# A change to a kernel

A Trainium2 kernel in raw Bass. Each change is traced through the code before it is run; then its result is given, and at the end why.

## The inputs

From the reference program:

~~~python
kernel_name = 'mk_conv_preact_d2_conv_nhwc768_r4_aff2fd'
~~~

The reference program's inputs, by name, type and shape:

~~~text
x: float32 [1, 16, 16, 192]
L0_conv_wq: float32 [192, 192]
L0_conv_bq: float32 [192]
L0_conv_wk: float32 [192, 192]
L0_conv_bk: float32 [192]
L0_conv_wv: float32 [192, 192]
L0_conv_bv: float32 [192]
L0_conv_wo: float32 [192, 192]
L0_conv_bo: float32 [192]
L0_conv_rel_pos_h: float32 [31, 16]
L0_conv_rel_pos_w: float32 [31, 16]
L1_conv_W_qkv: float32 [576, 192]
L1_conv_b_qkv: float32 [576]
L1_conv_A_q: float32 [4, 192]
L1_conv_B_q: float32 [192, 4]
L1_conv_A_v: float32 [4, 192]
L1_conv_B_v: float32 [192, 4]
L1_conv_rel_h: float32 [31, 16]
L1_conv_rel_w: float32 [31, 16]
L1_conv_W_proj: float32 [192, 192]
L1_conv_b_proj: float32 [192]
~~~

## The kernel

This version passes the check below. Parts that the changes do not touch are left out, as marked.

~~~python
from contextlib import ExitStack
import concourse.bass as bass
from concourse import mybir
F32 = mybir.dt.float32
F32R = mybir.dt.float32r
ALU = mybir.AluOpType
ACT = mybir.ActivationFunctionType
AX = mybir.AxisListType
LAYERS = 2
P = 128
HW = 16
T = HW * HW
TT = T // P
C = 192
CH = 96
NC = C // CH
NH = 12
D = C // NH
G4 = 4
NG = NH // G4
PAIRS = NH // 2
GROUP = C // 32
R = 2 * HW - 1
RANK = 4
EPS = 1e-5
# ... lines 26 to 33 stand in the diff
            return ctx.enter_context(nc.sbuf_tensor(name, shape, dt))
        def sem(name):
            return ctx.enter_context(nc.semaphore(name))
# ... lines 37 to 43 stand in the diff
        onehot = sb("onehot", [P, HW, HW])
        head_mask = sb("head_mask", [P, G4])
        pick_q = sb("pick_q", [P, G4, P], F32R)
        pick_k = sb("pick_k", [P, G4, 64], F32R)
        pick_rh = sb("pick_rh", [P, G4, P], F32R)
# ... lines 49 to 68 stand in the diff
        warm = sb("warm", [1, 1])
        gmean = sb("gmean", [CH, LAYERS, NC])
        ev = sb("ev", [CH, LAYERS, NC])
        vare = sb("vare", [CH, LAYERS, NC])
        rstd = sb("rstd", [CH, LAYERS, NC])
        xn = sb("xn", [CH + 1, NC, T])
        zq = sb("zq", [P, NG, T], F32R)
        zk = sb("zk", [P, NG, T], F32R)
        va = sb("va", [P, TT, NH, VW])
        rr_hi = sb("rr_hi", [P, NG, T], F32R)
        rr_lo = sb("rr_lo", [P, NG, T], F32R)
        qs = sb("qs", [P, NH, T], F32R)
        ks = sb("ks", [P, NH, T], F32R)
        nm = sb("nm", [P, PAIRS, 2, TT])
        nmhl = sb("nmhl", [P, PAIRS, TT, 2, 2], F32R)
        nmt = sb("nmt", [4, PAIRS, T], F32R)
        pt = sb("pt", [P, PAIRS, 2, TT, T])
        ot = sb("ot", [P, NG, T])
        rinv = sb("rinv", [P, NG, TT, G4])
        on = sb("on", [P, TT, C])
# ... lines 89 to 119 stand in the diff
        K_BANK = [0, 1, 2, 3, 0, 1]
        Q_BANK = [2, 3, 7, 4, 5, 6]
        S_BANK = [0, 1]
        ST_BANK = [2, 4]
# ... lines 124 to 164 stand in the diff
            sp.wait_ge(stored, 16)
        def rel_src(which, half):
            v = ps[0:64, REL_BANK + 2 * which + half, 0:8 * NG * HW]
            if which == 0:
                return v.rearrange("p (h g w) -> p g h w", g=NG, w=HW)
            return v.rearrange("p (w g h) -> p g h w", g=NG, h=HW)
        def rel_dst(tile, which, half):
            v = tile[64 * which:64 * which + 64, :, :].rearrange("p g (h w) -> p g h w", w=HW)
            return v[:, :, 8 * half:8 * half + 8, :] if which == 0 else v[:, :, :, 8 * half:8 * half + 8]
        def chunk_rows(which, g):
            m = 64 * (g + NG * which)
            return ps[m % P:m % P + 64, m // P, 0:T]
        @block.gpsimd
        def _(pool):
            def inverse_deviation(l):
                pool.wait_ge(var_sb, l + 1)
                pool.tensor_tensor(rstd[:, l, :], vare[:, l, :], pow_exp[:, :],
                                   ALU.pow).then_inc(rstd_sb, 1)
            pool.memset(ident[:, :], 0.0).then_inc(zeroed, 1)
            pool.wait_ge(zeroed, 1)
# ... lines 185 to 218 stand in the diff
            inverse_deviation(1)
        @block.scalar
# ... lines 221 to 236 stand in the diff
            copy(ident_r[:, :], ident[:, :]).then_inc(made_ident_r, 1)
# ... lines 238 to 254 stand in the diff
                act.wait_ge(ksel_ps, PAIRS * l + p + 1)
                copy(ks[0:64, 2 * p:2 * p + 2, :].rearrange("p a t -> p (a t)"),
                     ps[0:64, K_BANK[p], :]).then_inc(ks_act, 1)
            def query_tiles(l, p):
                act.wait_ge(qsel_ps, PAIRS * l + p + 1)
                copy(qs[:, 2 * p:2 * p + 2, :].rearrange("p a t -> p (a t)"),
                     ps[:, Q_BANK[p], :]).then_inc(qs_act, 1)
            def max_rows(l, p):
                act.wait_ge(nmt_ps, PAIRS * l + p + 1)
                copy(nmt[:, p, :], ps[0:4, NM_BANK, 0:T]).then_inc(nmt_sb, 1)
            def probabilities(l, p):
                act.wait_ge(st_ps, PAIRS * l + p + 1)
                act.activation(pt[:, p, :, :, :].rearrange("p a k t -> p a (k t)"),
                               ps[:, ST_BANK[p % 2]:ST_BANK[p % 2] + 2, :], ACT.Exp,
# ... lines 269 to 281 stand in the diff
                        copy((zq, zk)[which][0:64, g, :], chunk_rows(which, g)).then_inc(z_hi, 1)
                    if l == 0:
                        key_onehots(2 * which)
                        key_onehots(2 * which + 1)
                for which in range(2):
                    for half in range(2):
                        act.wait_ge(rel_ps, 4 * l + 2 * which + half + 1)
                        copy(rel_dst(rr_hi, which, half), rel_src(which, half)).then_inc(rr_hi_sb, 1)
                    if which == 0:
                        key_tiles(l, 0)
                        key_tiles(l, 2)
# ... lines 293 to 299 left out
                    if p == 0:
                        max_rows(l, 1)
                    probabilities(l, p)
                    if p + 2 < PAIRS:
                        max_rows(l, p + 2)
                for kc in range(2):
                    act.wait_ge(ont_ps, 2 * l + kc + 1)
                    copy(ont[0:ON_ROWS[kc], kc, :],
                         ps[0:ON_ROWS[kc], ONT_BANK[kc], 0:T]).then_inc(ont_sb, 1)
            act.wait_ge(y_ps, NC + 1)
            copy(res[:, 0, :], ps[:, Y_BANK, 0:C]).then_inc(res_act, 1)
# ... lines 311 to 318 stand in the diff
            dve.memset(pick_rl[:, :, 0:96].bitcast(F32), 0.0).then_inc(pick_zero, 1)
            dve.wait_ge(made_ident, 1)
            dve.tensor_reduce(head_mask[:, :], ident[:, :].rearrange("p (s j c) -> p j s c", s=2, j=G4),
                              AX.XY, ALU.add).then_inc(made_mask, 1)
            dve.wait_ge(made_gavg, 1)
            dve.tensor_tensor(gdev[:, :], ident[0:CH, 0:CH], gavg[:, :], ALU.subtract).then_inc(made_gdev, 1)
            def key_tiles(l, p):
                dve.wait_ge(ksel_ps, PAIRS * l + p + 1)
                dve.tensor_copy(ks[0:64, 2 * p:2 * p + 2, :].rearrange("p a t -> p (a t)"),
                                ps[0:64, K_BANK[p], :]).then_inc(ks_dve, 1)
            def normalise(l, g):
                dve.wait_ge(oq_ps, NG * l + g + 1)
                q = ps[:, O_BANK[g], T:2 * T].rearrange("p (t j d) -> p t j d", t=TT, j=G4)
                dve.reciprocal(rinv[:, g, :, :], q[:, :, :, D]).then_inc(ri_sb, 1)
                dve.wait_ge(ri_sb, NG * l + g + 1)
                dve.tensor_tensor(
                    on[:, :, 64 * g:64 * g + 64].rearrange("p t (j d) -> p t j d", d=D), q[:, :, :, 0:D],
                    rinv[:, g, :, :].unsqueeze(3).to_broadcast([P, TT, G4, D]), ALU.mult).then_inc(on_sb, 1)
            def query_tiles(l, p):
                dve.wait_ge(qsel_ps, PAIRS * l + p + 1)
                dve.tensor_copy(qs[:, 2 * p:2 * p + 2, :].rearrange("p a t -> p (a t)"),
                                ps[:, Q_BANK[p], :]).then_inc(qs_dve, 1)
            def maxima(l, p):
                for a in range(2):
                    dve.wait_ge(s_ps, NH * l + 2 * p + a + 1)
                    dve.tensor_reduce(nm[:, p, a, :], ps[:, S_BANK[a], :].rearrange("p (t k) -> p t k", k=T),
                                      AX.X, ALU.max, negate=True).then_inc(max_sb, 1)
                by_tile = nm[:, p, :, :].rearrange("p a t -> p t a")
                dve.wait_ge(max_sb, NH * l + 2 * p + 2)
                dve.tensor_copy(nmhl[:, p, :, :, 0], by_tile).then_inc(nm_hi, 1)
                dve.wait_ge(nm_hi, PAIRS * l + p + 1)
                dve.tensor_tensor(nmhl[:, p, :, :, 1], by_tile, nmhl[:, p, :, :, 0].bitcast(F32),
                                  ALU.subtract).then_inc(nm_lo, 1)
            def out_columns(l, n):
# ... lines 353 to 362 stand in the diff
                dve.wait_ge(bn, 4 * l + 4)
                dve.wait_ge(gn_ps, 2 * l + 1)
                for ic in range(NC):
                    dev = ps[0:CH, GN_BANK[l], 2 + ic:3 + ic]
                    dve.scalar_tensor_tensor(out=ev[:, l, ic:ic + 1], in0=dev, scalar=dev,
                                             in1=mv[:, l, ic, 1:2],
                                             op0=ALU.mult, op1=ALU.add).then_inc(ev_sb, 1)
                dve.tensor_copy(gmean[:, l, :], ps[0:CH, GN_BANK[l], 0:2]).then_inc(mean_sb, 1)
                dve.wait_ge(gn_ps, 2 * l + 2)
# ... lines 372 to 386 stand in the diff
                    for k in range(LAYERS):
                        dve.wait_ge(rello_sb, k + 1)
                        for part, half in enumerate((rel_hi, rel_lo)):
                            dve.tensor_tensor(
                                table[k][:, part, :, :, :].rearrange("p s r j -> p (s r) j"),
                                half[:, k, :].bitcast(F32).unsqueeze(2).to_broadcast([P, 2 * R, G4]),
                                head_mask[:, :].unsqueeze(1).to_broadcast([P, 2 * R, G4]),
                                ALU.mult).then_inc(tab_sb, 1)
                for which in range(2):
                    for g in range(NG):
                        z = (zq, zk)[which]
                        dve.wait_ge(z_hi, 6 * l + NG * which + g + 1)
                        dve.tensor_tensor(z[64:P, g, :], chunk_rows(which, g), z[0:64, g, :].bitcast(F32),
                                          ALU.subtract).then_inc(z_lo, 1)
                dve.wait_ge(v_ps, l + 1)
                dve.tensor_copy(va[:, :, :, 0:D], ps[:, V_BANK, 0:TT * C].rearrange(
                    "p (t h d) -> p t h d", t=TT, d=D)).then_inc(v_sb, 1)
                for which in range(2):
                    for half in range(2):
                        n = 4 * l + 2 * which + half + 1
                        dve.wait_ge(rr_hi_sb, n)
                        dve.tensor_tensor(rel_dst(rr_lo, which, half), rel_src(which, half),
                                          rel_dst(rr_hi, which, half).bitcast(F32),
                                          ALU.subtract).then_inc(rr_lo_sb, 1)
                    if which == 0:
                        key_tiles(l, 1)
                    else:
                        key_tiles(l, 3)
                        key_tiles(l, 5)
                query_tiles(l, 1)
# ... lines 417 to 437 stand in the diff
            dve.tensor_copy(res[:, 1, :], ps[:, Y_BANK + 1, 0:C]).then_inc(res_dve, 1)
        @block.tensor
        def _(pe):
            mm = pe.matmul
            def keep_busy(l, n):
# ... lines 443 to 464 stand in the diff
                pe.wait_ge(made_gdev, 1)
                mm(ps[0:CH, GN_BANK[l], 0:2], gavg[:, :], mv[:, l, :, 0], start=True, stop=True)
                mm(ps[0:CH, GN_BANK[l], 2:4], gdev[:, :], mv[:, l, :, 0], start=True,
                   stop=True).then_inc(gn_ps, 1)
            def group_variance(l):
# ... lines 470 to 478 stand in the diff
                else:
                    pe.wait_ge(ks_dve, len(K_DVE) * l + K_DVE.index(p) + 1)
            def queries_out(l, p):
                if p in Q_ACT:
                    pe.wait_ge(qs_act, len(Q_ACT) * l + Q_ACT.index(p) + 1)
                else:
                    pe.wait_ge(qs_dve, len(Q_DVE) * l + Q_DVE.index(p) + 1)
            def query_rows(l, p):
                if Q_BANK[p] < 4:
                    keys_out(l, K_BANK.index(Q_BANK[p]))
                else:
                    pe.wait_ge(rr_lo_sb, 4 * l + 4)
                for a in range(2):
                    h = 2 * p + a
                    mm(ps[:, Q_BANK[p], a * T:(a + 1) * T], pick_q[:, h % G4, :], zq[:, h // G4, :],
                       start=(a == 0), stop=False, skip_group_check=True)
            def relative_rows(l, p):
                for part, (pick, rr, split) in enumerate(((pick_rh, rr_hi, rr_hi_sb), (pick_rl, rr_lo, rr_lo_sb))):
                    pe.wait_ge(split, 4 * l + 4)
                    for a in range(2):
                        h = 2 * p + a
                        last = mm(ps[:, Q_BANK[p], a * T:(a + 1) * T], pick[:, h % G4, :], rr[:, h // G4, :],
                                  start=False, stop=(part == 1), skip_group_check=True)
                last.then_inc(qsel_ps, 1)
# ... lines 503 to 505 left out
            def scores(l, p):
# ... lines 507 to 511 left out
                for a in range(2):
                    if p >= 1:
                        pe.wait_ge(max_sb, NH * l + 2 * p + a - 1)
                    for t in range(TT):
                        last = mm(ps[:, S_BANK[a], t * T:(t + 1) * T],
                                  qs[:, 2 * p + a, t * P:(t + 1) * P], ks[:, 2 * p + a, :],
                                  start=True, stop=True)
                    last.then_inc(s_ps, 1)
            def scores_t(l, p):
# ... lines 521 to 526 left out
                for a in range(2):
                    for t in range(TT):
                        mm(ps[:, ST_BANK[p % 2] + a, t * T:(t + 1) * T],
                           ks[:, 2 * p + a, t * P:(t + 1) * P], qs[:, 2 * p + a, :],
                           start=(t == 0), stop=False, skip_group_check=True)
            def turn_max(l, p):
# ... lines 533 to 537 left out
                pe.wait_ge(nm_lo, PAIRS * l + p + 1)
                for t in range(TT):
                    last = mm(ps[0:4, NM_BANK, t * P:(t + 1) * P],
                              nmhl[:, p, t, :, :].rearrange("p a s -> p (a s)"), ident_r[:, :],
                              start=True, stop=True)
                last.then_inc(nmt_ps, 1)
            def add_max(l, p):
                if l == 0 and p == 0:
                    pe.wait_ge(made_ones4, 1)
                pe.wait_ge(nmt_sb, PAIRS * l + p + 1)
                for a in range(2):
                    for t in range(TT):
                        last = mm(ps[:, ST_BANK[p % 2] + a, t * T:(t + 1) * T], ones4[:, a, :], nmt[:, p, :],
                                  start=False, stop=True, skip_group_check=True)
                last.then_inc(st_ps, 1)
            def probs_v(l, n):
                g, heads = ((0, (0, 1, 2, 3)), (1, (0, 1, 2, 3)), (2, (0, 1)), (2, (2, 3)))[n]
                if n == 0:
                    queries_out(l, Q_BANK.index(O_BANK[0]))
                    pe.wait_ge(v_sb, l + 1)
                    pe.wait_ge(made_va, 1)
                elif n == 1:
                    pe.wait_ge(on_sb, NG * l + 1)
                elif n == 2:
                    pe.wait_ge(max_sb, NH * l + NH)
                pe.wait_ge(p_sb, PAIRS * l + (2, 4, 5, 6)[n])
                for t in range(TT):
                    for j in heads:
                        last = mm(ps[32 * j:32 * j + 32, O_BANK[g], 0:T], va[:, t, G4 * g + j, :],
                                  pt[:, 2 * g + j // 2, j % 2, t, :], start=(t == 0), stop=(t == TT - 1))
                last.then_inc(o_ps, 1)
            def turn_out(l, g):
                pe.wait_ge(ot_sb, 4 * l + (1, 2, 4)[g])
                for t in range(TT):
                    last = pe.transpose(ps[:, O_BANK[g], T + t * P:T + (t + 1) * P],
                                        ot[:, g, t * P:(t + 1) * P], ident[:, :])
                last.then_inc(oq_ps, 1)
            def turn_on(l, kc):
                pe.wait_ge(on_sb, NG * l + 2 + kc)
                for t in range(TT):
                    last = pe.transpose(ps[0:ON_ROWS[kc], ONT_BANK[kc], t * P:(t + 1) * P],
                                        on[:, t, kc * P:kc * P + ON_ROWS[kc]], ident[:, :])
# ... lines 580 to 595 stand in the diff
                if l == 0:
                    return mm(ps[0:CH, Y_BANK + m, 0:T], wout[0][0:k, kc, m * CH:(m + 1) * CH],
# ... lines 598 to 681 stand in the diff
                        if which == 0:
                            moving = zq[:, :, i * HW:(i + 1) * HW]
                        else:
                            moving = zq[:, :, :].rearrange("p g (h w) -> p g h w", w=HW)[:, :, :, i]
                        b, c = REL_BANK + 2 * which + i // 8, (i % 8) * NG * HW
                        for part in range(2):
                            last = mm(ps[0:64, b, c:c + NG * HW],
                                      table[l][:, part, which, HW - 1 - i:2 * HW - 1 - i, :].rearrange(
                                          "p r j -> p (r j)"), moving, start=(part == 0), stop=(part == 1))
                        if i % 8 == 7:
                            last.then_inc(rel_ps, 1)
                    for p in ((0, 1, 2), (3, 4, 5))[which]:
                        if p == 0:
                            pe.wait_ge(made_pick, 2)
# ... lines 696 to 699 left out
                        for a in range(2):
                            h = 2 * p + a
                            last = mm(ps[0:64, K_BANK[p], a * T:(a + 1) * T], pick_k[:, h % G4, :],
                                      zk[:, h // G4, :], start=True, stop=True)
                        last.then_inc(ksel_ps, 1)
                pe.wait_ge(pick_zero, 4)
                pe.wait_ge(made_pick, 6)
# ... lines 707 to 721 left out
                for p in range(PAIRS):
                    if p + 1 < PAIRS:
                        scores_t(l, p + 1)
                    if p + 3 < PAIRS:
                        scores(l, p + 3)
                    if p + 2 < PAIRS:
                        turn_max(l, p + 2)
                    if p + 1 < PAIRS:
                        add_max(l, p + 1)
                    if p in (2, 4):
                        probs_v(l, p // 2 - 1)
                    if p == 5:
# ... lines 734 to 753 stand in the diff
                turn_on(l, 1)
# ... lines 755 to 773 stand in the diff
    attention_layers(nc, *args)
    r = _run(nc, [arrays], core_ids=[0])
    return r.results[0]["out_0_dram"]
~~~

## The check

Each version is built for the chip and then run in the instruction-level simulator with its race detector on. The run must end, and the outputs must be finite and agree with the reference within bounds. A version can fail by a data race, a semaphore race, a deadlock, NaN or inf, wrong values, a read of memory that it has not written, or a refusal by the build. The simulator fills memory that was never written with NaN and refuses most reads of bytes that still belong to an earlier tile. The race detector takes semaphore waits and drains, with what follows from them, as order. Queue order serves between TensorE's matmuls and transposes, except in the row-tile case below; on another engine it does not order a compute instruction's write after an earlier compute instruction's read, whatever the distance. It also counts as data races, when nothing orders them, two engines on one PSUM bank and 32-partition quadrant, reads included; two matmuls from different row tiles of one tiling mode into one bank and quadrant; and two Pool instructions in which different Q7 cores both read or both write the same 16 partitions, the cores being counted from each operand's start partition. A wait on an engine's compute instruction covers its earlier compute instructions. Most reads of SBUF or PSUM bytes last written under another tensor's name are refused, padding included.

## Change 1, to the kernel above

~~~diff
--- before.py
+++ after.py
@@ -26,8 +26,7 @@
 SCALE = [float(D) ** 0.5, float(D) ** -0.5]
 LORA_SCALE = 1.0 / RANK
 VW = 32
-def attention_layers(nc, x, wq, bq, wk, bk, wv, bv, wo, bo, rel_h0, rel_w0,
-                     w_qkv, b_qkv, a_q, b_q, a_v, b_v, rel_h1, rel_w1, w_proj, b_proj, out):
+def attention_layers(nc, x, w_in0, w_out0, w_in1, w_out1, lora, rel, out):
     ctx = ExitStack()
     with ctx:
         def sb(name, shape, dt=F32):
@@ -37,7 +36,6 @@
         ident = sb("ident", [P, P])
         ident_r = sb("ident_r", [P, P], F32R)
         busy = sb("busy", [P, T], mybir.dt.bfloat16)
-        anti = sb("anti", [R, R])
         gavg = sb("gavg", [CH, CH])
         gdev = sb("gdev", [CH, CH])
         pow_exp = sb("pow_exp", [CH, NC])
@@ -49,20 +47,13 @@
         pick_rl = sb("pick_rl", [P, G4, P], F32R)
         ones4_raw = sb("ones4_raw", [4, 2, P])
         ones4 = sb("ones4", [4, 2, P], F32R)
-        wqk = [sb(f"wqk{l}", [CH + 1, NC, 2 * C]) for l in range(LAYERS)]
-        wvv = [sb(f"wvv{l}", [CH + 1, NC, C]) for l in range(LAYERS)]
+        win = [sb(f"win{l}", [CH + 1, NC, 3 * C]) for l in range(LAYERS)]
         wout = [sb(f"wout{l}", [P, 2, C]) for l in range(LAYERS)]
-        wraw = sb("wraw", [CH, 6, C])
-        wpraw = sb("wpraw", [CH, NC, C])
-        lora_a = sb("lora_a", [RANK, 2, C])
-        lora_b = sb("lora_b", [CH, 2, NC, RANK])
-        lora_bt = sb("lora_bt", [RANK, 2, C])
-        rel_raw = sb("rel_raw", [R, 4, D])
-        rel_rep = sb("rel_rep", [R, 4, 8, D])
+        lora_ab = sb("lora_ab", [RANK, 4, C])
+        rel_raw = sb("rel_raw", [P, LAYERS, 2 * R])
         rel_hi = sb("rel_hi", [P, LAYERS, 2 * R], F32R)
         rel_lo = sb("rel_lo", [P, LAYERS, 2 * R], F32R)
         table = [sb(f"table{l}", [P, 2, 2, R, G4], F32R) for l in range(LAYERS)]
-        xin = sb("xin", [P, TT, C])
         xt = [sb(f"xt{l}", [CH, NC, T]) for l in range(LAYERS)]
         stats = sb("stats", [CH, LAYERS, NC, 6])
         mv = sb("mv", [CH, LAYERS, NC, 2])
@@ -89,31 +80,29 @@
         ont = sb("ont", [P, 2, T])
         res = sb("res", [P, TT, C])
         ps = ctx.enter_context(nc.psum_tensor("ps", [P, 8, 512], F32))
-        ld_x, ld_wqk, ld_wv, ld_rel, ld_wo, ld_qkv = (sem(n) for n in (
-            "ld_x", "ld_wqk", "ld_wv", "ld_rel", "ld_wo", "ld_qkv"))
-        ld_b1, ld_lora, ld_proj, ld_bproj, stored = (sem(n) for n in (
-            "ld_b1", "ld_lora", "ld_proj", "ld_bproj", "stored"))
-        zeroed, made_ident, made_anti, made_gavg, made_ones4, made_xones, made_va = (sem(n) for n in (
-            "zeroed", "made_ident", "made_anti", "made_gavg", "made_ones4", "made_xones", "made_va"))
-        made_gdev, made_mask, made_pick, made_rep = (sem(n) for n in (
-            "made_gdev", "made_mask", "made_pick", "made_rep"))
+        ld_x, ld_rel, ld_lora, stored = (sem(n) for n in ("ld_x", "ld_rel", "ld_lora", "stored"))
+        ld_win = [sem(f"ld_win{l}") for l in range(LAYERS)]
+        ld_wout = [sem(f"ld_wout{l}") for l in range(LAYERS)]
+        zeroed, made_ident, made_gavg, made_ones4, made_ones, made_va = (sem(n) for n in (
+            "zeroed", "made_ident", "made_gavg", "made_ones4", "made_ones", "made_va"))
+        made_gdev, made_mask, made_pick = (sem(n) for n in ("made_gdev", "made_mask", "made_pick"))
         pick_zero, made_keys, made_ident_r, made_busy = (sem(n) for n in (
             "pick_zero", "made_keys", "made_ident_r", "made_busy"))
-        (xt_ps, tab_ps, gn_ps, qk_ps, v_ps, rel_ps, ksel_ps, qsel_ps, s_ps, st_ps, nmt_ps, o_ps,
-         oq_ps, ont_ps, y_ps, bt_ps, wt_ps, wpt_ps) = (sem(n) for n in (
-            "xt_ps", "tab_ps", "gn_ps", "qk_ps", "v_ps", "rel_ps", "ksel_ps", "qsel_ps", "s_ps",
-            "st_ps", "nmt_ps", "o_ps", "oq_ps", "ont_ps", "y_ps", "bt_ps", "wt_ps", "wpt_ps"))
+        (gn_ps, qk_ps, v_ps, rel_ps, ksel_ps, qsel_ps, s_ps, st_ps, nmt_ps, o_ps, oq_ps, ont_ps,
+         y_ps, lora_ps) = (sem(n) for n in (
+            "gn_ps", "qk_ps", "v_ps", "rel_ps", "ksel_ps", "qsel_ps", "s_ps", "st_ps", "nmt_ps",
+            "o_ps", "oq_ps", "ont_ps", "y_ps", "lora_ps"))
         (warmed, xt_sb, relhi_sb, z_hi, rr_hi_sb, ks_act, qs_act, nmt_sb, p_sb, ont_sb,
-         wv_sb, wpt_sb, res_act) = (sem(n) for n in (
+         res_act) = (sem(n) for n in (
             "warmed", "xt_sb", "relhi_sb", "z_hi", "rr_hi_sb", "ks_act", "qs_act", "nmt_sb", "p_sb",
-            "ont_sb", "wv_sb", "wpt_sb", "res_act"))
+            "ont_sb", "res_act"))
         (rello_sb, tab_sb, bn, var_sb, ev_sb, mean_sb, xn_sb, z_lo, v_sb, rr_lo_sb, ks_dve, qs_dve,
-         max_sb, nm_hi, nm_lo, ot_sb, ri_sb, on_sb, bt_sb, wt_sb, res_dve) = (sem(n) for n in (
+         max_sb, nm_hi, nm_lo, ot_sb, ri_sb, on_sb, wl_sb, res_dve) = (sem(n) for n in (
             "rello_sb", "tab_sb", "bn", "var_sb", "ev_sb", "mean_sb", "xn_sb", "z_lo", "v_sb",
             "rr_lo_sb", "ks_dve", "qs_dve", "max_sb", "nm_hi", "nm_lo", "ot_sb", "ri_sb", "on_sb",
-            "bt_sb", "wt_sb", "res_dve"))
+            "wl_sb", "res_dve"))
         rstd_sb = sem("rstd_sb")
-        X_BANK = [[0, 1], [2, 3]]
+        X_BANK = [2, 3]
         GN_BANK, VAR_BANK = [4, 5], [5, 0]
         V_BANK = 3
         REL_BANK = 4
@@ -124,41 +113,25 @@
         O_BANK, NM_BANK = [6, 6, 1], 7
         ONT_BANK = [7, 4]
         Y_BANK = 2
-        BT_BANK, WQK_BANK, WV_BANK, WP_BANK = 0, 0, 6, 7
-        BUSY_BEFORE_QK = [4, 34]
+        LORA_BANK = 6
+        BUSY_AT_START, BUSY_BEFORE_VARIANCE, BUSY_BEFORE_QK = 29, [6, 0], [13, 28]
         BUSY_BANK = [7, 4]
         K_ACT, K_DVE = (0, 2, 4), (1, 3, 5)
         Q_ACT, Q_DVE = (0, 2, 3, 4, 5), (1,)
         ON_ROWS = [P, C - P]
-        tokens = x.rearrange("b h w c -> (b h w) c").rearrange("(t p) c -> p t c", p=P)
         out_tokens = out.rearrange("b h w c -> (b h w) c").rearrange("(t p) c -> p t c", p=P)
-        def row(v):
-            return v.rearrange("(a n) -> a n", a=1)
-        def chunks(w):
-            return w.rearrange("(k p) n -> p k n", p=CH)
         block = ctx.enter_context(nc.Block())
         @block.sync
         def _(sp):
-            sp.dma_start(xin[:, :, :], tokens).then_inc(ld_x, 16)
-            for n, rel in enumerate((rel_h0, rel_w0, rel_h1, rel_w1)):
-                sp.dma_start(rel_raw[:, n, :], rel).then_inc(ld_rel, 16)
-            sp.dma_start(wqk[0][0:CH, :, 0:C], chunks(wq)).then_inc(ld_wqk, 16)
-            sp.dma_start(wqk[0][0:CH, :, C:2 * C], chunks(wk)).then_inc(ld_wqk, 16)
-            sp.dma_start(wqk[0][CH:CH + 1, 0, 0:C], row(bq)).then_inc(ld_wqk, 16)
-            sp.dma_start(wqk[0][CH:CH + 1, 0, C:2 * C], row(bk)).then_inc(ld_wqk, 16)
-            sp.dma_start(wvv[0][0:CH, :, :], chunks(wv)).then_inc(ld_wv, 16)
-            sp.dma_start(wvv[0][CH:CH + 1, 0, :], row(bv)).then_inc(ld_wv, 16)
-            sp.dma_start(wraw[:, :, :], chunks(w_qkv)).then_inc(ld_qkv, 16)
-            for s, (a, b) in enumerate(((a_q, b_q), (a_v, b_v))):
-                sp.dma_start(lora_a[:, s, :], a).then_inc(ld_lora, 16)
-                sp.dma_start(lora_b[:, s, :, :], chunks(b)).then_inc(ld_lora, 16)
-            sp.dma_start(wout[0][:, 0, :], wo[0:P, :]).then_inc(ld_wo, 16)
-            sp.dma_start(wout[0][0:C - P, 1, :], wo[P:C, :]).then_inc(ld_wo, 16)
-            sp.dma_start(wout[0][C - P:C - P + 1, 1, :], row(bo)).then_inc(ld_wo, 16)
-            sp.dma_start(wpraw[:, :, :], chunks(w_proj)).then_inc(ld_proj, 16)
-            sp.dma_start(wqk[1][CH:CH + 1, 0, :], row(b_qkv)[:, 0:2 * C]).then_inc(ld_b1, 16)
-            sp.dma_start(wvv[1][CH:CH + 1, 0, :], row(b_qkv)[:, 2 * C:3 * C]).then_inc(ld_b1, 16)
-            sp.dma_start(wout[1][C - P:C - P + 1, 1, :], row(b_proj)).then_inc(ld_bproj, 16)
+            sp.dma_start(xt[0][:, :, :], x.rearrange("(k p) t -> p k t", p=CH)).then_inc(ld_x, 16)
+            sp.dma_start(rel_raw[:, :, :], rel).then_inc(ld_rel, 16)
+            for l, (w_in, w_out) in enumerate(((w_in0, w_out0), (w_in1, w_out1))):
+                sp.dma_start(win[l][:, 0, :], w_in[0:CH + 1, :]).then_inc(ld_win[l], 16)
+                sp.dma_start(win[l][0:CH, 1, :], w_in[CH + 1:C + 1, :]).then_inc(ld_win[l], 16)
+                if l == 0:
+                    sp.dma_start(lora_ab[:, :, :], lora).then_inc(ld_lora, 16)
+                sp.dma_start(wout[l][:, 0, :], w_out[0:P, :]).then_inc(ld_wout[l], 16)
+                sp.dma_start(wout[l][0:C - P + 1, 1, :], w_out[P:C + 1, :]).then_inc(ld_wout[l], 16)
             sp.wait_ge(res_act, 1)
             sp.wait_ge(res_dve, 1)
             sp.dma_start(out_tokens, res[:, :, :]).then_inc(stored, 16)
@@ -185,34 +158,31 @@
             pool.affine_select(out=ident[:, :], in_=ident[:, :], compare_op=ALU.not_equal, fill=1.0,
                                base=0, pattern=[[-1, P]], channel_multiplier=1).then_inc(made_ident, 1)
             pool.memset(gavg[:, :], 1.0 / GROUP).then_inc(zeroed, 1)
-            pool.memset(anti[:, :], 0.0).then_inc(zeroed, 1)
-            pool.wait_ge(zeroed, 3)
-            pool.affine_select(out=anti[:, :], in_=anti[:, :], compare_op=ALU.not_equal, fill=1.0,
-                               base=-(R - 1), pattern=[[1, R]], channel_multiplier=1).then_inc(made_anti, 1)
+            pool.wait_ge(zeroed, 2)
             gv = gavg[:, :].rearrange("p (g k) -> p g k", k=GROUP)
             pool.affine_select(out=gv, in_=gv, compare_op=ALU.is_ge, fill=0.0, base=0,
                                pattern=[[-GROUP, CH // GROUP], [0, GROUP]],
                                channel_multiplier=1).then_inc(zeroed, 1)
-            pool.wait_ge(zeroed, 4)
+            pool.wait_ge(zeroed, 3)
             pool.affine_select(out=gv, in_=gv, compare_op=ALU.is_ge, fill=0.0, base=GROUP - 1,
                                pattern=[[GROUP, CH // GROUP], [0, GROUP]],
                                channel_multiplier=-1).then_inc(made_gavg, 1)
             pool.memset(pow_exp[:, :], -0.5).then_inc(zeroed, 1)
             pool.memset(onehot[:, :, :], 0.0).then_inc(zeroed, 1)
             for n, steps in enumerate(([-1, 0], [0, -1], [-1, 0], [0, -1])):
-                pool.wait_ge(zeroed, 6 + n)
+                pool.wait_ge(zeroed, 5 + n)
                 pool.affine_select(out=onehot[:, :, :], in_=onehot[:, :, :], compare_op=ALU.not_equal,
                                    fill=1.0, base=-(64 + D * n), pattern=[[s_, HW] for s_ in steps],
                                    channel_multiplier=1).then_inc(zeroed, 1)
             inverse_deviation(0)
             pool.memset(va[:, :, :, D:VW], 0.0).then_inc(zeroed, 1)
             pool.memset(ones4_raw[:, :, :], 1.0).then_inc(zeroed, 1)
-            pool.wait_ge(zeroed, 12)
+            pool.wait_ge(zeroed, 11)
             pool.memset(va[:, :, :, D:D + 1], 1.0).then_inc(made_va, 1)
             pool.affine_select(out=ones4_raw[:, :, :], in_=ones4_raw[:, :, :],
                                compare_op=ALU.is_ge, fill=0.0, base=0, pattern=[[-2, 2], [0, P]],
                                channel_multiplier=1).then_inc(zeroed, 1)
-            pool.wait_ge(zeroed, 13)
+            pool.wait_ge(zeroed, 12)
             pool.affine_select(out=ones4[:, :, :], in_=ones4_raw[:, :, :],
                                compare_op=ALU.is_ge, fill=0.0, base=1, pattern=[[2, 2], [0, P]],
                                channel_multiplier=-1).then_inc(made_ones4, 1)
@@ -221,16 +191,11 @@
         def _(act):
             def copy(dst, src, scale=1.0):
                 return act.activation(dst, src, ACT.Copy, scale=scale)
-            def layer_input(l):
+            def layer_input():
                 for ic in range(NC):
-                    act.wait_ge(bn, 4 * l + ic + 1)
-                    copy(xt[l][:, ic, :], ps[0:CH, X_BANK[l][ic], 0:T]).then_inc(xt_sb, 1)
+                    act.wait_ge(bn, 4 + ic + 1)
+                    copy(xt[1][:, ic, :], ps[0:CH, X_BANK[ic], 0:T]).then_inc(xt_sb, 1)
             act.activation(warm[:, :], nc.const_aps.scalar_like(0.0, warm[:, :]), ACT.Exp).then_inc(warmed, 1)
-            layer_input(0)
-            act.wait_ge(ld_rel, 64)
-            for n in range(4):
-                copy(rel_rep[:, n, :, :],
-                     rel_raw[:, n, :].unsqueeze(1).to_broadcast([R, 8, D])).then_inc(made_rep, 1)
             act.wait_ge(made_ident, 1)
             by_head = ident[:, :].rearrange("p (s j c) -> p j s c", s=2, j=G4)
             by_pos = ident[:, :].rearrange("p (k j) -> p j k", j=G4)
@@ -238,17 +203,16 @@
             for n in range(2):
                 copy(pick_k[:, :, :].rearrange("p j (s r c) -> p r j s c", s=2, r=2)[:, n],
                      by_head).then_inc(made_pick, 1)
-            act.wait_ge(tab_ps, 1)
+            act.wait_ge(ld_rel, 16)
             for l in range(LAYERS):
-                copy(rel_hi[:, l, :], ps[:, 3, l * 2 * R:(l + 1) * 2 * R],
-                     scale=1.0 / SCALE[l]).then_inc(relhi_sb, 1)
+                copy(rel_hi[:, l, :], rel_raw[:, l, :], scale=1.0 / SCALE[l]).then_inc(relhi_sb, 1)
             for n in range(2):
                 copy(pick_q[:, :, 0:64].rearrange("p j (r s c) -> p r j s c", s=2, r=2)[:, n],
                      by_head).then_inc(made_pick, 1)
             copy(pick_rh[:, :, 64:96], by_pos).then_inc(made_pick, 1)
             copy(pick_rl[:, :, 96:128], by_pos).then_inc(made_pick, 1)
             def key_onehots(n):
-                act.wait_ge(zeroed, 10)
+                act.wait_ge(zeroed, 9)
                 copy(ks[64:P, 3 * n:3 * n + 3, :], onehot[64:P, :, :].rearrange("p a b -> p (a b)")
                      .unsqueeze(1).to_broadcast([64, 3, T])).then_inc(made_keys, 1)
             def key_tiles(l, p):
@@ -269,13 +233,7 @@
                                scale=SCALE[l]).then_inc(p_sb, 1)
             for l in range(LAYERS):
                 if l == 1:
-                    layer_input(1)
-                    act.wait_ge(wt_ps, 3)
-                    copy(wvv[1][0:CH, :, :].rearrange("p k n -> p (k n)"),
-                         ps[0:CH, WV_BANK, 0:2 * C]).then_inc(wv_sb, 1)
-                    act.wait_ge(wpt_ps, 1)
-                    copy(wout[1][:, 0, :], ps[:, WP_BANK, 0:C]).then_inc(wpt_sb, 1)
-                    copy(wout[1][0:C - P, 1, :], ps[0:C - P, WP_BANK, C:2 * C]).then_inc(wpt_sb, 1)
+                    layer_input()
                 for which in range(2):
                     for g in range(NG):
                         act.wait_ge(qk_ps, 3 * l + (64 * (g + NG * which)) // P + 1)
@@ -311,8 +269,8 @@
         @block.vector
         def _(dve):
             dve.memset(busy[:, :], 0.0).then_inc(made_busy, 1)
-            dve.memset(xn[CH:CH + 1, 0, :], 1.0).then_inc(made_xones, 1)
-            dve.memset(ont[C - P:C - P + 1, 1, :], 1.0).then_inc(made_xones, 1)
+            dve.memset(xn[CH:CH + 1, 0, :], 1.0).then_inc(made_ones, 1)
+            dve.memset(ont[C - P:C - P + 1, 1, :], 1.0).then_inc(made_ones, 1)
             dve.memset(pick_q[:, :, 64:P].bitcast(F32), 0.0).then_inc(pick_zero, 1)
             dve.memset(pick_rh[:, :, 0:64].bitcast(F32), 0.0).then_inc(pick_zero, 1)
             dve.memset(pick_rh[:, :, 96:P].bitcast(F32), 0.0).then_inc(pick_zero, 1)
@@ -353,10 +311,22 @@
                 g, r0, r1 = ((0, 0, P), (1, 0, P), (2, 0, 64), (2, 64, P))[n]
                 dve.wait_ge(o_ps, 4 * l + n + 1)
                 dve.tensor_copy(ot[r0:r1, g, :], ps[r0:r1, O_BANK[g], 0:T]).then_inc(ot_sb, 1)
+            def lora(s):
+                dve.wait_ge(ld_win[1], 32)
+                dve.wait_ge(lora_ps, s + 1)
+                cols = win[1][0:CH, :, 2 * s * C:(2 * s + 1) * C]
+                dve.scalar_tensor_tensor(
+                    out=cols, in0=ps[0:CH, LORA_BANK + s, 0:2 * C].rearrange("p (k n) -> p k n", k=NC),
+                    scalar=LORA_SCALE, in1=cols, op0=ALU.mult, op1=ALU.add).then_inc(wl_sb, 1)
             for l in range(LAYERS):
                 for ic in range(NC):
-                    dve.wait_ge((xt_ps, y_ps)[l], ic + 1)
-                    dve.bn_stats(stats[:, l, ic, :], ps[0:CH, X_BANK[l][ic], 0:T]).then_inc(bn, 1)
+                    if l == 0:
+                        dve.wait_ge(ld_x, 16)
+                        source = xt[0][:, ic, :]
+                    else:
+                        dve.wait_ge(y_ps, ic + 1)
+                        source = ps[0:CH, X_BANK[ic], 0:T]
+                    dve.bn_stats(stats[:, l, ic, :], source).then_inc(bn, 1)
                 for ic in range(NC):
                     dve.wait_ge(bn, 4 * l + ic + 1)
                     dve.bn_aggr(mv[:, l, ic, :], stats[:, l, ic, :]).then_inc(bn, 1)
@@ -372,15 +342,20 @@
                 dve.tensor_scalar(vare[:, l, :], ps[0:CH, VAR_BANK[l], 0:2], EPS, None,
                                   ALU.add).then_inc(var_sb, 1)
                 dve.wait_ge(mean_sb, l + 1)
-                dve.wait_ge(xt_sb, NC * l + NC)
+                if l == 1:
+                    dve.wait_ge(xt_sb, NC)
+                if l == 1:
+                    lora(0)
                 dve.wait_ge(rstd_sb, l + 1)
                 for ic in range(NC):
                     dve.tensor_scalar(xn[0:CH, ic, :], xt[l][:, ic, :], gmean[:, l, ic:ic + 1],
                                       rstd[:, l, ic:ic + 1], ALU.subtract, ALU.mult).then_inc(xn_sb, 1)
+                if l == 1:
+                    lora(1)
                 if l == 0:
                     dve.wait_ge(relhi_sb, LAYERS)
                     for k in range(LAYERS):
-                        dve.scalar_tensor_tensor(out=rel_lo[:, k, :], in0=ps[:, 3, k * 2 * R:(k + 1) * 2 * R],
+                        dve.scalar_tensor_tensor(out=rel_lo[:, k, :], in0=rel_raw[:, k, :],
                                                  scalar=1.0 / SCALE[k], in1=rel_hi[:, k, :].bitcast(F32),
                                                  op0=ALU.mult, op1=ALU.subtract).then_inc(rello_sb, 1)
                     dve.wait_ge(made_mask, 1)
@@ -417,21 +392,10 @@
                 for p in range(PAIRS):
                     maxima(l, p)
                 out_columns(l, 0)
-                if l == 0:
-                    dve.wait_ge(bt_ps, 1)
-                    dve.tensor_scalar(lora_bt[:, :, :].rearrange("p a n -> p (a n)"),
-                                      ps[0:RANK, BT_BANK, 0:2 * C], LORA_SCALE, None,
-                                      ALU.mult).then_inc(bt_sb, 1)
                 normalise(l, 0)
                 out_columns(l, 1)
-                if l == 0:
-                    dve.wait_ge(wt_ps, 1)
-                    dve.tensor_copy(wqk[1][0:CH, 0, :], ps[0:CH, WQK_BANK, 0:2 * C]).then_inc(wt_sb, 1)
                 normalise(l, 1)
                 out_columns(l, 2)
-                if l == 0:
-                    dve.wait_ge(wt_ps, 2)
-                    dve.tensor_copy(wqk[1][0:CH, 1, :], ps[0:CH, WQK_BANK, 0:2 * C]).then_inc(wt_sb, 1)
                 out_columns(l, 3)
                 normalise(l, 2)
             dve.wait_ge(y_ps, NC + 2)
@@ -443,22 +407,7 @@
                 for _ in range(n):
                     mm(ps[:, BUSY_BANK[l], 0:P], busy[:, 0:P], busy[:, 0:P], start=True, stop=True)
             pe.wait_ge(made_busy, 1)
-            keep_busy(0, 20)
-            pe.wait_ge(ld_x, 16)
-            pe.wait_ge(made_ident, 1)
-            for ic in range(NC):
-                for t in range(TT):
-                    last = pe.transpose(ps[0:CH, ic, t * P:(t + 1) * P], xin[:, t, ic * CH:(ic + 1) * CH],
-                                        ident[:, :])
-                last.then_inc(xt_ps, 1)
-            keep_busy(0, 7)
-            def relative_tables():
-                pe.wait_ge(made_anti, 1)
-                pe.wait_ge(made_rep, 4)
-                for n in range(4):
-                    last = mm(ps[:, 3, n * R:(n + 1) * R], rel_rep[:, n, :, :].rearrange("r b c -> r (b c)"),
-                              anti[:, :], start=True, stop=True)
-                last.then_inc(tab_ps, 1)
+            keep_busy(0, BUSY_AT_START)
             def group_means(l):
                 pe.wait_ge(bn, 4 * l + 4)
                 pe.wait_ge(made_gavg, 1)
@@ -470,9 +419,6 @@
                 pe.wait_ge(ev_sb, 2 * l + 2)
                 mm(ps[0:CH, VAR_BANK[l], 0:2], gavg[:, :], ev[:, l, :], start=True,
                    stop=True).then_inc(gn_ps, 1)
-            def turn(dst, src, first, last):
-                return mm(dst, src, ident[0:CH, 0:CH], start=first, stop=last, is_transpose=True,
-                          skip_group_check=True)
             def keys_out(l, p):
                 if p in K_ACT:
                     pe.wait_ge(ks_act, len(K_ACT) * l + K_ACT.index(p) + 1)
@@ -580,16 +526,16 @@
                 last.then_inc(ont_ps, 1)
             def residual(l):
                 pe.wait_ge(p_sb, PAIRS * l + PAIRS - 1)
-                pe.wait_ge(xt_sb, NC * l + NC)
+                if l == 1:
+                    pe.wait_ge(xt_sb, NC)
                 for m in range(2):
-                    for n in range(2):
-                        if l == 0:
-                            mm(ps[0:CH, Y_BANK + m, n * P:(n + 1) * P], xin[:, n, m * CH:(m + 1) * CH],
-                               ident[:, :], start=(n == 0), stop=False, is_transpose=True,
-                               skip_group_check=True)
-                        else:
-                            mm(ps[:, Y_BANK + m, n * CH:(n + 1) * CH], xt[1][:, n, m * P:(m + 1) * P],
-                               ident[0:CH, 0:CH], start=(n == 0), stop=False, is_transpose=True,
+                    if l == 0:
+                        mm(ps[0:CH, Y_BANK + m, 0:T], ident[0:CH, 0:CH], xt[0][:, m, :], start=True,
+                           stop=False, skip_group_check=True)
+                    else:
+                        for ic in range(NC):
+                            mm(ps[:, Y_BANK + m, ic * CH:(ic + 1) * CH], xt[1][:, ic, m * P:(m + 1) * P],
+                               ident[0:CH, 0:CH], start=(ic == 0), stop=False, is_transpose=True,
                                skip_group_check=True)
             def output_product(l, kc, m):
                 k = ON_ROWS[kc] + kc
@@ -598,84 +544,45 @@
                               ont[0:k, kc, :], start=False, stop=(kc == 1), skip_group_check=True)
                 return mm(ps[:, Y_BANK + m, 0:C], ont[0:k, kc, m * P:(m + 1) * P],
                           wout[1][0:k, kc, :], start=False, stop=(kc == 1), skip_group_check=True)
-            def lora_columns():
-                pe.wait_ge(ld_lora, 64)
-                pe.wait_ge(max_sb, NH)
-                for s in range(2):
-                    for k in range(NC):
-                        last = pe.transpose(ps[0:RANK, BT_BANK, s * C + k * CH:s * C + (k + 1) * CH],
-                                            lora_b[:, s, k, :], ident[0:CH, 0:CH])
-                last.then_inc(bt_ps, 1)
-            def qk_weights(ic):
-                pe.wait_ge(ld_qkv, 16)
-                pe.wait_ge(bt_sb, 1)
-                if ic == 1:
-                    pe.wait_ge(wt_sb, 1)
-                for b in range(4):
-                    turn(ps[0:CH, WQK_BANK, b * CH:(b + 1) * CH], wraw[:, b, ic * CH:(ic + 1) * CH],
-                         b == 0, b == 3)
-                mm(ps[0:CH, WQK_BANK, 0:C], lora_a[:, 0, ic * CH:(ic + 1) * CH], lora_bt[:, 0, :],
-                   start=False, stop=True, skip_group_check=True).then_inc(wt_ps, 1)
-            def v_weights():
-                pe.wait_ge(on_sb, NG)
+            def lora_columns(s):
+                pe.wait_ge(ld_lora, 16)
                 for ic in range(NC):
-                    for b in range(2):
-                        turn(ps[0:CH, WV_BANK, ic * C + b * CH:ic * C + (b + 1) * CH],
-                             wraw[:, 4 + b, ic * CH:(ic + 1) * CH], ic + b == 0, ic + b == 2)
-                for ic in range(NC):
-                    last = mm(ps[0:CH, WV_BANK, ic * C:(ic + 1) * C], lora_a[:, 1, ic * CH:(ic + 1) * CH],
-                              lora_bt[:, 1, :], start=False, stop=True, skip_group_check=True)
-                last.then_inc(wt_ps, 1)
-            def out_weights():
-                pe.wait_ge(ld_proj, 16)
-                pe.wait_ge(ont_sb, 1)
-                for b in range(NC):
-                    pe.transpose(ps[:, WP_BANK, b * CH:(b + 1) * CH], wpraw[:, b, 0:P], ident[0:CH, 0:CH])
-                    last = pe.transpose(ps[0:C - P, WP_BANK, C + b * CH:C + (b + 1) * CH], wpraw[:, b, P:C],
-                                        ident[0:CH, 0:CH])
-                last.then_inc(wpt_ps, 1)
+                    last = mm(ps[0:CH, LORA_BANK + s, ic * C:(ic + 1) * C],
+                              lora_ab[:, s, ic * CH:(ic + 1) * CH], lora_ab[:, 2 + s, :],
+                              start=True, stop=True)
+                last.then_inc(lora_ps, 1)
             for l in range(LAYERS):
                 if l == 1:
-                    v_weights()
+                    lora_columns(0)
                 group_means(l)
-                if l == 0:
-                    keep_busy(0, 5)
-                else:
-                    out_weights()
+                if l == 1:
+                    lora_columns(1)
+                keep_busy(l, BUSY_BEFORE_VARIANCE[l])
                 group_variance(l)
-                if l == 0:
-                    relative_tables()
                 keep_busy(l, BUSY_BEFORE_QK[l])
                 pe.wait_ge(xn_sb, 2 * l + 1)
-                if l == 0:
-                    pe.wait_ge(made_xones, 2)
-                    pe.wait_ge(ld_wqk, 64)
-                else:
-                    pe.wait_ge(ld_b1, 32)
-                    pe.wait_ge(wt_sb, 2)
-                for ic, rows in enumerate((CH + 1, CH)):
+                pe.wait_ge(made_ones, 2)
+                pe.wait_ge(ld_win[l], 32)
+                if l == 1:
+                    pe.wait_ge(wl_sb, 1)
+                for ic, m in ((0, 0), (0, 1), (1, 0), (1, 1), (0, 2), (1, 2)):
+                    if (ic, m) == (1, 0):
+                        pe.wait_ge(xn_sb, 2 * l + 2)
+                    rows = CH + 1 - ic
+                    last = mm(ps[:, m, 0:T], win[l][0:rows, ic, m * P:(m + 1) * P], xn[0:rows, ic, :],
+                              start=(ic == 0), stop=(ic == 1))
                     if ic == 1:
-                        pe.wait_ge(xn_sb, 2 * l + 2)
-                    for m in range(3):
-                        last = mm(ps[:, m, 0:T], wqk[l][0:rows, ic, m * P:(m + 1) * P], xn[0:rows, ic, :],
-                                  start=(ic == 0), stop=(ic == 1))
-                        if ic == 1:
-                            last.then_inc(qk_ps, 1)
-                if l == 0:
-                    pe.wait_ge(ld_wv, 32)
-                    pe.wait_ge(rello_sb, LAYERS)
-                else:
-                    pe.wait_ge(wv_sb, 1)
+                        last.then_inc(qk_ps, 1)
+                if l == 1:
+                    pe.wait_ge(wl_sb, 2)
                 for t in range(TT):
-                    mm(ps[:, V_BANK, t * C:(t + 1) * C], xn[:, 0, t * P:(t + 1) * P], wvv[l][:, 0, :],
-                       start=True, stop=False)
+                    mm(ps[:, V_BANK, t * C:(t + 1) * C], xn[:, 0, t * P:(t + 1) * P],
+                       win[l][:, 0, 2 * C:3 * C], start=True, stop=False)
                     last = mm(ps[:, V_BANK, t * C:(t + 1) * C], xn[0:CH, 1, t * P:(t + 1) * P],
-                              wvv[l][0:CH, 1, :], start=False, stop=True)
+                              win[l][0:CH, 1, 2 * C:3 * C], start=False, stop=True)
                 last.then_inc(v_ps, 1)
                 if l == 0:
                     pe.wait_ge(tab_sb, 4)
-                else:
-                    pe.wait_ge(wpt_sb, 2)
                 pe.wait_ge(z_lo, 6 * l + NG)
                 for which in range(2):
                     for i in range(HW):
@@ -734,20 +641,11 @@
                         probs_v(l, 2)
                     if p in (3, 5):
                         turn_out(l, (p - 3) // 2)
-                    if l == 0:
-                        if p == 3:
-                            lora_columns()
-                        if p >= 4:
-                            qk_weights(p - 4)
                 residual(l)
                 probs_v(l, 3)
                 turn_on(l, 0)
                 turn_out(l, 2)
-                if l == 0:
-                    pe.wait_ge(ld_wo, 48)
-                else:
-                    pe.wait_ge(ld_bproj, 16)
-                    pe.wait_ge(wpt_sb, 2)
+                pe.wait_ge(ld_wout[l], 32)
                 pe.wait_ge(ont_sb, 2 * l + 1)
                 for m in range(2):
                     output_product(l, 0, m)
@@ -755,19 +653,32 @@
                 pe.wait_ge(ont_sb, 2 * l + 2)
                 for m in range(2):
                     output_product(l, 1, m).then_inc(y_ps, 1)
-_INS = ["x", "L0_conv_wq", "L0_conv_bq", "L0_conv_wk", "L0_conv_bk", "L0_conv_wv", "L0_conv_bv", "L0_conv_wo",
-        "L0_conv_bo", "L0_conv_rel_pos_h", "L0_conv_rel_pos_w", "L1_conv_W_qkv", "L1_conv_b_qkv", "L1_conv_A_q",
-        "L1_conv_B_q", "L1_conv_A_v", "L1_conv_B_v", "L1_conv_rel_h", "L1_conv_rel_w", "L1_conv_W_proj",
-        "L1_conv_b_proj"]
 def kernel(**inputs):
     import numpy as _np
     import concourse.bacc as _bacc
     from concourse import mybir as _mybir
     from concourse.bass_utils import run_bass_kernel_spmd as _run
     nc = _bacc.Bacc("TRN2", target_bir_lowering=False, num_devices=1)
+    w = {name: _np.asarray(a) for name, a in inputs.items()}
+    def with_bias(row, weights, bias):
+        return _np.insert(weights, row, bias, axis=0)
+    def columns(rel):
+        return _np.tile(rel[::-1].T, (P // D, 1))
+    packed = {
+        "x": w["x"].reshape(T, C).T,
+        "w_in0": with_bias(CH, _np.concatenate([w[f"L0_conv_w{n}"] for n in "qkv"], axis=1),
+                           _np.concatenate([w[f"L0_conv_b{n}"] for n in "qkv"])),
+        "w_out0": with_bias(C, w["L0_conv_wo"], w["L0_conv_bo"]),
+        "w_in1": with_bias(CH, w["L1_conv_W_qkv"].T, w["L1_conv_b_qkv"]),
+        "w_out1": with_bias(C, w["L1_conv_W_proj"].T, w["L1_conv_b_proj"]),
+        "lora": _np.stack([w["L1_conv_A_q"], w["L1_conv_A_v"], w["L1_conv_B_q"].T, w["L1_conv_B_v"].T], axis=1),
+        "rel": _np.concatenate([columns(w[n]) for n in ("L0_conv_rel_pos_h", "L0_conv_rel_pos_w",
+                                                        "L1_conv_rel_h", "L1_conv_rel_w")], axis=1)
+        .reshape(P, LAYERS, 2 * R),
+    }
     arrays, args = {}, []
-    for name in _INS:
-        a = _np.ascontiguousarray(inputs[name])
+    for name, a in packed.items():
+        a = _np.ascontiguousarray(a)
         arrays[f"in_{name}_dram"] = a
         args.append(nc.dram_tensor(f"in_{name}_dram", a.shape, _mybir.dt.from_np(a.dtype), kind="ExternalInput").ap())
     args.append(nc.dram_tensor("out_0_dram", (1, HW, HW, C), F32, kind="ExternalOutput").ap())
~~~

### Trace

1. Hunks in order.
 - Signature: eight packed DRAM arguments.
 - Buffers: `anti`, `wqk`, `wvv`, `wraw`, `wpraw`, `lora_*`, `rel_rep`, `xin` go; `win`, `lora_ab` come; `rel_raw` becomes [128,2,62].
 - Semaphores: `ld_win[l]`, `ld_wout[l]`, `made_ones`, `lora_ps`, `wl_sb` new; many removed.
 - Banks: `X_BANK=[2,3]`, `LORA_BANK=6` (6 and 7); new busy counts.
 - sync: new loads. Pool: `anti` removed, `zeroed` thresholds down by one.
 - ACT: `layer_input` for layer 1 only; `rel_hi` from SBUF; weight copies removed.
 - DVE: `lora(s)`; `bn_stats` from `xt[0]`; `rel_lo` from `rel_raw`; weight evacuations removed.
 - PE: input transposes, `relative_tables` and weight transposes removed; residual by identity matmul; `lora_columns(s)`; QK order changed.
 - Host: packing.

2. Host shapes. `np.insert` at row 96 of [192,576] gives 193 rows: 0..95, bias, 96..191. `win[l][:,0,:]` takes rows 0:97, so the bias is on partition 96, opposite the ones row of `xn`; `win[l][0:CH,1,:]` takes 97:193, 96 rows. `w_out` has its bias at row 192; rows 128:193 are 65 rows, the bias on partition 64, opposite `ont[C - P:C - P + 1, 1, :]`. `output_product` uses k=65 for kc=1. The old code transposed `w_qkv` and `w_proj` but not the layer 0 weights; the `.T` uses match. Dictionary order x, w_in0, w_out0, w_in1, w_out1, lora, rel equals the parameter order.

3. Relative tables. The old product gave out[16b+c, j] = rel[30-j, c], since `anti` is one where r+j=30. `rel[::-1].T` tiled 8 times is the same [128,31]. Four joined are 124 columns, reshaped (2,62): h0,w0 then h1,w1, as before. `lora` in the DVE block is a local function; does it shadow the DRAM argument used by `sp.dma_start(lora_ab[:, :, :], lora)`? The sync function is a different scope, so no.

4. Load semaphores. `ld_x`, `ld_rel` and `ld_lora` each have one DMA, waited at 16. `ld_win[l]` and `ld_wout[l]` have two, waited only at 32, the full total, so no partial mix of the two can satisfy a wait. DVE reads `rel_raw` after `relhi_sb` 2, and ACT made that after `ld_rel` 16. PE reads `xt[0]` in `residual(0)` with no wait of its own on `ld_x`; `bn` 4, waited in `group_means(0)`, follows DVE's `ld_x` wait. Ordered.

5. Pool counts. ident 1, gavg memset 2, first affine 3, pow_exp 4, onehot memset 5. The loop waits 5,6,7,8 and reaches 6,7,8,9. ACT's `key_onehots` waits 9, the last onehot write. va memset 10, ones4_raw 11, wait 11, affine 12, wait 12. All agree.

6. PE lost `wait_ge(made_ident, 1)`. Is `ident` ordered at its first PE read? The reads are `turn_out`, `residual`, `turn_on`. PE waits `made_gavg` in `group_means(0)`, a later Pool instruction, and the wait covers the earlier ones; `made_pick` 2 also follows ACT's own wait. Closed.

7. Layer 0 statistics. `bn_stats` reads `xt[0][:, ic, :]`, SBUF [96,256]; bn becomes 1,2, then aggr 3,4. `xt_sb` now rises only in layer 1, to 2; DVE and PE wait NC=2 there, and in layer 0 nobody waits. ACT in layer 1 waits `4 + ic + 1` = 5,6, after DVE's read of bank 2 and bank 3 respectively. So ACT and DVE never share a bank unordered: at bn 5 ACT takes bank 2 while DVE is on 3, and ACT takes 3 only after bn 6.

8. `residual(0)`: ident[96,96] stationary, `xt[0][:, m, :]` moving, into banks 2 and 3, columns 0:256, partitions 0:96, `start=True`. That clears and sets the bits over exactly the columns that `output_product` then accumulates with `start=False`. Identity transposed times X is X, the value the old transposes gave. `p_sb` at 5 covers ACT's last read of banks 2,3 (p=4, `ST_BANK[0]`=2). Row start is partition 0 for all these matmuls, so no differing row tiles.

9. `lora_columns(0)` at layer 1 writes bank 6. The last readers of bank 6 before that are DVE's `out_columns` and `normalise` for g=0,1; PE waited `on_sb` 3 in `turn_on(0,1)`, after all of them. `lora_columns(1)` writes bank 7: its last reader is ACT's `ont` copy for kc=0, and PE waited `ont_sb` 1 and 2. Each call makes two closed groups at columns 0:192 and 192:384, both `start=True`; the second clears bits only, and the first no longer accumulates. Data intact.

10. Is the LoRA algebra right? Stationary A[:, ic chunk] is [4,96], moving B.T is [4,192]: the product is the increment to W.T rows of chunk ic. Times `LORA_SCALE`, added to columns 0:192 for s=0 and 384:576 for s=1, i.e. q and v. The bias row on partition 96 is outside 0:CH. The operands are one PSUM and one SBUF tensor, both at partition 0, shapes [96,2,192]; the Trainium skill's PSUM page allows VectorE one PSUM tensor input and that holds. Output equals in1 exactly, element for element.

11. Reuse and order around `wl_sb`. QK matmuls wait `ld_win[1]` 32 and `wl_sb` 1; they read columns 0:384. DVE's `lora(1)` may be writing then, but columns 384:576 of each chunk: disjoint bytes. The V matmuls wait `wl_sb` 2. Relative matmuls into banks 6,7 come after that, hence after both DVE reads. Busy matmuls in layer 1 use bank 4, whose `ont` reader was waited at `ont_sb` 2; DVE meanwhile reads bank 5, 0, 6 or 7. In layer 0, busy uses 7 while DVE reads 4 and 5. No shared bank.

12. Deadlock in layer 1? PE issues lora 0, means (needs bn 8), lora 1, variance (needs ev_sb 4), then waits xn_sb 3. DVE: stats, aggr, ev, variance, `lora(0)` needs `lora_ps` 1, already issued; then rstd, xn, `lora(1)` needs `lora_ps` 2, issued before variance. Pool needs only `var_sb` 2. No cycle.

13. QK order (0,0),(0,1),(1,0),(1,1),(0,2),(1,2). Each m has its own bank; start is at ic=0 and stop at ic=1. `xn_sb` 2l+2 is waited before the first ic=1. Increments come in order m=0,1,2, matching ACT's thresholds (g+3*which)*64//128+1. Bank 2 in layer 1 is rewritten only after `xn_sb` 3, which follows `xt_sb` 2 and thus ACT's reads. rows = 97 then 96; `made_ones` 2 covers the ones row. Bank 0, variance in layer 1, is read by DVE before xn, so it is free.

14. Removed waits. `rello_sb` guarded bank 3 against the table reads, which no longer touch PSUM; `tab_sb` 4 still guards the tables. The `max_sb` NH wait in the old `lora_columns` has its twin in `probs_v` n=2, so bank 0 is safe for `VAR_BANK[1]`. The `wt_sb`, `wv_sb`, `wpt_sb` chains went with both their sides. SBUF and semaphore use shrink.

15. Weighing. No fault was found. The riskiest new access is DVE's in-place update of `win[1]` from banks 6 and 7 beside running QK matmuls; `pe.wait_ge(wl_sb, 1)`, `pe.wait_ge(wl_sb, 2)` and disjoint columns close it. A residual risk is a slip in lines left out, all unchanged. The forecast is a pass.

Verdict before the run: it passes the check (chance of passing: 90 in 100).

### Result

The version passed the check.

## Why change 1 passed

A near version failed with a semaphore race:

~~~text
SemaphoreRace: PE (I-609) waits for semaphore $102 ld_win >= 32, which can be met by SP (I-54) (incremented it to 16), SP (I-55) (incremented it to 32) and also by SP (I-59) (incremented it to 48), SP (I-60) (incremented it to 64): on hardware the wait may pass after either.
~~~

From that version to this one (the hunks that bear on the fault; 5 others are left out):

~~~diff
--- before.py
+++ after.py
@@ -81,6 +81,7 @@
         res = sb("res", [P, TT, C])
         ps = ctx.enter_context(nc.psum_tensor("ps", [P, 8, 512], F32))
-        ld_x, ld_rel, ld_win, ld_wout, ld_lora, stored = (sem(n) for n in (
-            "ld_x", "ld_rel", "ld_win", "ld_wout", "ld_lora", "stored"))
+        ld_x, ld_rel, ld_lora, stored = (sem(n) for n in ("ld_x", "ld_rel", "ld_lora", "stored"))
+        ld_win = [sem(f"ld_win{l}") for l in range(LAYERS)]
+        ld_wout = [sem(f"ld_wout{l}") for l in range(LAYERS)]
         zeroed, made_ident, made_gavg, made_ones4, made_ones, made_va = (sem(n) for n in (
             "zeroed", "made_ident", "made_gavg", "made_ones4", "made_ones", "made_va"))
@@ -126,10 +127,10 @@
             sp.dma_start(rel_raw[:, :, :], rel).then_inc(ld_rel, 16)
             for l, (w_in, w_out) in enumerate(((w_in0, w_out0), (w_in1, w_out1))):
-                sp.dma_start(win[l][:, 0, :], w_in[0:CH + 1, :]).then_inc(ld_win, 16)
-                sp.dma_start(win[l][0:CH, 1, :], w_in[CH + 1:C + 1, :]).then_inc(ld_win, 16)
+                sp.dma_start(win[l][:, 0, :], w_in[0:CH + 1, :]).then_inc(ld_win[l], 16)
+                sp.dma_start(win[l][0:CH, 1, :], w_in[CH + 1:C + 1, :]).then_inc(ld_win[l], 16)
                 if l == 0:
                     sp.dma_start(lora_ab[:, :, :], lora).then_inc(ld_lora, 16)
-                sp.dma_start(wout[l][:, 0, :], w_out[0:P, :]).then_inc(ld_wout, 16)
-                sp.dma_start(wout[l][0:C - P + 1, 1, :], w_out[P:C + 1, :]).then_inc(ld_wout, 16)
+                sp.dma_start(wout[l][:, 0, :], w_out[0:P, :]).then_inc(ld_wout[l], 16)
+                sp.dma_start(wout[l][0:C - P + 1, 1, :], w_out[P:C + 1, :]).then_inc(ld_wout[l], 16)
             sp.wait_ge(res_act, 1)
             sp.wait_ge(res_dve, 1)
@@ -541,24 +545,25 @@
                 return mm(ps[:, Y_BANK + m, 0:C], ont[0:k, kc, m * P:(m + 1) * P],
                           wout[1][0:k, kc, :], start=False, stop=(kc == 1), skip_group_check=True)
-            def lora_columns():
+            def lora_columns(s):
                 pe.wait_ge(ld_lora, 16)
-                pe.wait_ge(on_sb, 2)
-                for s in range(2):
-                    for ic in range(NC):
-                        last = mm(ps[0:CH, LORA_BANK + s, ic * C:(ic + 1) * C],
-                                  lora_ab[:, s, ic * CH:(ic + 1) * CH], lora_ab[:, 2 + s, :],
-                                  start=True, stop=True)
-                    last.then_inc(lora_ps, 1)
+                for ic in range(NC):
+                    last = mm(ps[0:CH, LORA_BANK + s, ic * C:(ic + 1) * C],
+                              lora_ab[:, s, ic * CH:(ic + 1) * CH], lora_ab[:, 2 + s, :],
+                              start=True, stop=True)
+                last.then_inc(lora_ps, 1)
             for l in range(LAYERS):
-                keep_busy(l, BUSY_BEFORE_MEANS[l])
+                if l == 1:
+                    lora_columns(0)
                 group_means(l)
-                keep_busy(l, BUSY_BEFORE_VARIANCE)
+                if l == 1:
+                    lora_columns(1)
+                keep_busy(l, BUSY_BEFORE_VARIANCE[l])
                 group_variance(l)
-                keep_busy(l, BUSY_BEFORE_QK)
+                keep_busy(l, BUSY_BEFORE_QK[l])
                 pe.wait_ge(xn_sb, 2 * l + 1)
                 pe.wait_ge(made_ones, 2)
-                pe.wait_ge(ld_win, 32 * (l + 1))
-                if l == 1:
-                    pe.wait_ge(wl_sb, 2)
+                pe.wait_ge(ld_win[l], 32)
+                if l == 1:
+                    pe.wait_ge(wl_sb, 1)
                 for ic, m in ((0, 0), (0, 1), (1, 0), (1, 1), (0, 2), (1, 2)):
                     if (ic, m) == (1, 0):
@@ -639,11 +646,9 @@
                 turn_on(l, 0)
                 turn_out(l, 2)
-                pe.wait_ge(ld_wout, 32 * (l + 1))
+                pe.wait_ge(ld_wout[l], 32)
                 pe.wait_ge(ont_sb, 2 * l + 1)
                 for m in range(2):
                     output_product(l, 0, m)
                 turn_on(l, 1)
-                if l == 0:
-                    lora_columns()
                 pe.wait_ge(ont_sb, 2 * l + 2)
                 for m in range(2):
~~~

Weight loading is where this could most easily have broken. In the near version both layers' four `win` loads incremented one `ld_win`, and SP issued them all without waiting. PE waited `ld_win, 32 * (l + 1)`, so at layer 0 it waited for 32. The message says I-54 and I-55 can meet that wait, and so can I-59 and I-60, which bring the count to 48 and 64: in the order of the code, layer 1's two `win` loads. Layer 0's QK matmuls could then have started on weights that had not landed.

The deciding rule comes from the message and the Trainium skill's DMA page: when transfers in flight share a semaphore, the increments of a later one can fill the count, because completion is not in issue order. The hazard is real on trn2 by that page; not run there.

Here `ld_win = [sem(f"ld_win{l}") for l in range(LAYERS)]` gives each layer its own semaphore with exactly two loads of 16, and `pe.wait_ge(ld_win[l], 32)` asks for the whole total. `ld_wout[l]` has the same form; the message does not name `ld_wout`.

The near diff also moves the LoRA products on PE into layer 1. `pe.wait_ge(wl_sb, 1)` guards the q columns before QK and `pe.wait_ge(wl_sb, 2)` the v columns before V. The k columns between them are not updated.

The trace in hindsight. The forecast was right. Step 4 decided it: two loads per `ld_win[l]` and `ld_wout[l]`, each waited only at the full 32. Steps 9 to 12 closed the moved LoRA update, its banks 6 and 7 and the `wl_sb` waits. Two details in the trace were wrong, neither of which bears on the verdict. Step 1 counts eight packed arguments, but there are seven and `out`. Step 8 says that `start=True` clears the bits over exactly the columns written, but by the Trainium skill's PSUM page it clears them over the whole bank in the quadrants written; only the setting is limited to those columns. The run settles the doubt left in step 15 about omitted lines, as far as the simulator goes; no step took its finding from such a line.

To carry over. When several DMAs issued without waits between them share a semaphore, check that every wait on it asks for the total of all increments that can be outstanding; a wait for the first layer's share needs a semaphore per layer, or the later layer's loads ordered after that wait or after the first layer's increments.
